# A change to a kernel

A Trainium2 kernel in raw Bass. Each change is traced through the code before it is run; then its result is given, and at the end why.

## The inputs

From the reference program:

~~~python
kernel_name = 'mk_adj_resnorm_d1_adj_r2_fb7ef5'
~~~

The reference program's inputs, by name, type and shape:

~~~text
x: float32 [128, 128, 384]
adj: float32 [128, 128, 128]
L0_gnn_Wl: float32 [2, 384, 384]
L0_gnn_bl: float32 [2, 384]
L0_gnn_Ws: float32 [2, 384, 384]
L0_gnn_bs: float32 [2, 384]
L0_gnn_Wr: float32 [2, 384, 384]
L0_gnn_br: float32 [2, 384]
L0_gnn_ln_w: float32 [2, 384]
L0_gnn_ln_b: float32 [2, 384]
~~~

## The kernel

This version passes the check below. Parts that the changes do not touch are left out, as marked.

~~~python
from contextlib import ExitStack
import concourse.bass as bass
from concourse import mybir
F32 = mybir.dt.float32
F32R = mybir.dt.float32r
ALU = mybir.AluOpType
ACT = mybir.ActivationFunctionType
AX = mybir.AxisListType
P = 128
B = 32
UP, LOW, SELF = range(3)
HI, LO = range(2)
TERMS = [(HI, HI), (LO, HI), (HI, LO)]
NEGMAX, EXPSUM, ADJSUM, DENOM, DIAG, COLS = range(6)
ATTN_EPS = 1e-10
GNN_EPS = 1e-12
OUT_EPS = 1e-5
MOST = 3.4e38
def graph_block(nc: bass.Bass, xT: bass.AP, x: bass.AP, adj: bass.AP, WT: bass.AP, bias: bass.AP,
# ... lines 20 to 30 stand in the diff
        def bank(name, shape):
            return ctx.enter_context(nc.psum_tensor(name, shape, F32))
        def sem(name):
            return ctx.enter_context(nc.semaphore(name))
        w_raw = sb("w_raw", [P, 2, 3, C, D])
        w = sb("w", [P, 2, 3, 2, C, D], F32R)
        bias_all = sb("bias_all", [P, 2, 3, D])
        gain1 = sb("gain1", [P, C])
        shift1 = sb("shift1", [P, C])
        gain2 = sb("gain2", [P, D])
        shift2 = sb("shift2", [P, D])
        ident = sb("ident", [P, P])
        ident_r = sb("ident_r", [P, P], F32R)
        sides = sb("sides", [P, 2, P])
        neg_half = sb("neg_half", [P, 1])
        xt_raw = sb("xt_raw", [P, 2, C, N])
        xn = sb("xn", [P, 2, D])
        adj_tile = [sb("adj_layer1", [P, 2, N]), sb("adj_layer2", [P, 2, N])]
        hT = [sb("hT_layer1", [P, 2, 2, C, N], F32R), sb("hT_layer2", [P, 2, 2, C, N], F32R)]
        cross = [sb(f"cross{k}", [P, N], F32R) for k in (1, 2)]
        U = [sb(f"scores{k}", [P, N]) for k in (1, 2)]
        A = [sb(f"attn{k}", [P, N]) for k in (1, 2)]
# ... lines 53 to 60 stand in the diff
        proj_split = [sb(f"proj_split{k}", [P, 2, 2, D], F32R) for k in (1, 2)]
        gathered = sb("gathered", [P, D])
        normed = sb("normed", [P, D])
        stats6 = sb("stats6", [P, 3, 6])
        rows = [sb(f"rows{k}", [P, 2, COLS]) for k in (1, 2)]
        y = sb("y", [P, D])
        moments = sb("moments", [P, 3, 2])
        neg_mean = sb("neg_mean", [P, 3])
        eps_units = [sb(f"eps_units{k}", [P, 2]) for k in (1, 2)]
        veps = sb("veps", [P, 3])
        rstd = sb("rstd", [P, 3])
        nbias = sb("nbias", [P, 3])
        o = sb("o", [P, 2, D])
        p_proj = bank("p_proj", [P, 3, 512])
        p_gather = [bank("p_gather1", [P, 512]), bank("p_gather2", [P, 512])]
        p_score = [bank("p_score1", [P, 4, N]), bank("p_score2", [P, 4, N])]
        E = [p_score[0][:, 2, :], p_score[1][:, 2, :]]
# ... lines 78 to 85 stand in the diff
        s_w = [[sem(f"s_w{k}_{name}") for name in ("up", "low", "self")] for k in (1, 2)]
        s_bias = [sem("s_bias1"), sem("s_bias2")]
        s_const = sem("s_const")
        s_xt = [sem("s_xt_even"), sem("s_xt_odd")]
# ... lines 90 to 97 stand in the diff
        s_ident_r = sem("s_ident_r")
        s_ident_p = sem("s_ident_p")
        s_w_hi = [[sem(f"s_w_hi{k}_{name}") for name in ("up", "low", "self")] for k in (1, 2)]
        s_w_lo = [sem("s_w_lo1"), sem("s_w_lo2")]
        def per_layer(name):
            return [sem(f"{name}1"), sem(f"{name}2")]
        s_hi = per_layer("s_hi")
        s_lo = per_layer("s_lo")
        s_parts = per_layer("s_parts")
        s_score = per_layer("s_score")
        s_cross = per_layer("s_cross")
        s_negmax = per_layer("s_negmax")
# ... lines 110 to 116 stand in the diff
        s_side = per_layer("s_side")
        s_side_hi = per_layer("s_side_hi")
        s_side_lo = per_layer("s_side_lo")
        s_proj = per_layer("s_proj")
        s_self = per_layer("s_self")
        s_biased = per_layer("s_biased")
        s_self_biased = per_layer("s_self_biased")
        s_proj_hi = per_layer("s_proj_hi")
        s_proj_lo = per_layer("s_proj_lo")
        s_gather = per_layer("s_gather")
        s_whole = per_layer("s_whole")
        s_stats = per_layer("s_stats")
        s_moments = per_layer("s_moments")
        s_veps = per_layer("s_veps")
        s_rstd = per_layer("s_rstd")
        s_nbias = sem("s_nbias")
        s_normed = sem("s_normed")
        s_rows_blocks = sem("s_rows_blocks")
        s_normedT = sem("s_normedT")
        s_relu = sem("s_relu")
        s_scaled = sem("s_scaled")
        s_shifted = sem("s_shifted")
        s_y = sem("s_y")
        s_y_stats = sem("s_y_stats")
        s_y_moments = sem("s_y_moments")
        s_y_rstd = sem("s_y_rstd")
        s_y_nbias = sem("s_y_nbias")
        s_y_veps = sem("s_y_veps")
        s_o = sem("s_o")
        def live(i, b):
            return not isinstance(i, int) or 0 <= b < G
        def done(eng, s, b):
            if not isinstance(b, int) or b >= 0:
                eng.wait_ge(s, b + 1)
# ... lines 151 to 167 stand in the diff
            eng.wait_ge(s, count)
        def low_projections(op, eng, k, b):
            done(eng, s_proj_hi[k], b)
# ... lines 171 to 177 stand in the diff
            for i in range(FIRST):
                iteration(i, i % 2)
            with eng.Fori(FIRST, LAST - UNROLL + 1, UNROLL) as i:
                for n in range(UNROLL):
                    iteration(i + n, n % 2)
            for i in range(LAST, END):
                iteration(i, i % 2)
        def col(tile, slot, k):
            return tile[:, slot, k:k + 1]
        block = ctx.enter_context(nc.Block())
        @block.sync
        def _(sp):
            for b in (0, 1, 2):
                if b == 2:
                    done(sp, s_lo[0], 0)
                sp.dma_start(xt_raw[:, b % 2], xT[b]).then_inc(s_xt[b % 2], 16)
                if b == 0:
                    for which in range(3):
                        sp.dma_start(w_raw[:, 0, which], WT[0, :, which]).then_inc(s_w[0][which], 16)
                if b < 2:
                    sp.dma_start(adj_tile[0][:, b], adj[b]).then_inc(s_adj[0][b], 16)
                if b == 1:
                    sp.dma_start(bias_all[:, 0], bias[0].partition_broadcast(P)).then_inc(s_bias[0], 16)
                    for which in range(3):
                        sp.dma_start(w_raw[:, 1, which], WT[1, :, which]).then_inc(s_w[1][which], 16)
                    sp.dma_start(bias_all[:, 1], bias[1].partition_broadcast(P)).then_inc(s_bias[1], 16)
                    sp.dma_start(gain1[:], gain_cols).then_inc(s_const, 16)
# ... lines 205 to 259 stand in the diff
        @block.tensor
        def _(pe):
            def score_step(k, slot, n):
                return nc.tensor.matmul(p_score[k][:, HI:LO + 1, :], hT[k][:, slot, HI, n, :],
                                        hT[k][:, slot, HI:LO + 1, n, :], start=(n == 0), stop=(n == C - 1))
            def project_step(k, slot, which, n):
                c, (mv, st) = n // 3, TERMS[n % 3]
                return nc.tensor.matmul(p_proj[:, which, 0:D], hT[k][:, slot, st, c, :],
                                        w[:, k, which, mv, c, :], start=(n == 0), stop=(n == 8))
            def project_and_score(i, k, b, slot, other, b_other, slot_other, b_before, first, last_part,
# ... lines 270 to 274 left out
                for n in range(18):
                    if project:
                        if isinstance(b, int) and b == 0 and n % 3 == 0:
                            pe.wait_ge(s_w_lo[k], n // 3 + 1)
                        last = project_step(k, slot, UP + n // 9, n % 9)
                    if score and n == first:
                        done(pe, s_lo[other], b_other)
                        done(pe, s_diag[other], b_other - 1)
                    if score and n >= first and (n - first) % 2 == 0 and (n - first) // 2 < C:
                        step = score_step(other, slot_other, (n - first) // 2)
                        if (n - first) // 2 == C - 1:
                            step.then_inc(s_parts[other], 1)
                    if b_gather is not None and n == 16:
                        gather(k, b_gather)
                    if score and n == last_part:
                        done(pe, s_cross[other], b_other)
                        nc.tensor.matmul(p_score[other][:, HI, :], cross[other][:], ident_r[:], start=False,
# ... lines 292 to 299 stand in the diff
                        pe.wait_ge(s_w_lo[k], 3 * C)
                    for n in range(9):
                        last = project_step(k, slot, SELF, n)
                    last.then_inc(s_self[k], 1)
            def gather(k, b):
                done(pe, s_side_lo[k], b)
                done(pe, s_proj_lo[k], b)
                done(pe, s_whole[0] if k == 0 else s_y, b - 1)
                for side in (UP, LOW):
                    for n, (mv, st) in enumerate(TERMS):
                        last = nc.tensor.matmul(p_gather[k][:, 0:D], AT_split[k][:, st, side, :],
                                                proj_split[k][:, mv, side, :],
                                                start=(side == UP and n == 0), stop=(side == LOW and n == 2))
                last.then_inc(s_gather[k], 1)
# ... lines 314 to 342 stand in the diff
                done(dve, s_whole[k], b)
                nc.vector.bn_stats(stats6[:, k], ctx_rows[k]).then_inc(s_stats[k], 1)
                done_apart(dve, s_stats[k], b)
                nc.vector.bn_aggr(moments[:, k], stats6[:, k]).then_inc(s_moments[k], 1)
            def row_variance(k, b, slot):
                done(dve, s_moments[k], b)
                done(dve, s_denom2[k], b)
                return nc.vector.tensor_scalar(veps[:, k:k + 1], eps_units[k][:, slot:slot + 1], GNN_EPS,
                                               moments[:, k, 1:2], ALU.mult, ALU.add)
            def normalise_layer1(i, q):
                row_moments(0, i - 1, q)
                row_variance(0, i - 1, q)
# ... lines 355 to 361 stand in the diff
                                               op1=ALU.mult).then_inc(s_scaled, 1)
            def output_rows(i, p):
                b = i - 4
                done(dve, s_rstd[1], b)
                done(dve, s_scaled, b)
                nc.vector.scalar_tensor_tensor(out=ctx_rows[1], in0=ctx_rows[1], scalar=rstd[:, 1:2],
                                               in1=shift2[:], op0=ALU.mult, op1=ALU.add).then_inc(s_shifted, 1)
                done(dve, s_shifted, b)
                moved(dve, s_xn, b, p)
                done(dve, s_o, b - 1)
                nc.vector.scalar_tensor_tensor(out=y[:], in0=ctx_rows[1], scalar=0.0,
                                               in1=xn[:, p, :], op0=ALU.max,
                                               op1=ALU.add).then_inc(s_y, 1)
                done(dve, s_y, b)
                nc.vector.bn_stats(stats6[:, 2], y[:]).then_inc(s_y_stats, 1)
                done_apart(dve, s_y_stats, b)
                nc.vector.bn_aggr(moments[:, 2], stats6[:, 2]).then_inc(s_y_moments, 1)
                done(dve, s_y_moments, b)
                nc.vector.tensor_scalar(veps[:, 2:3], moments[:, 2, 1:2], OUT_EPS, None, ALU.add)
                nc.vector.tensor_scalar(neg_mean[:, 2:3], moments[:, 2, 0:1], -1.0, None,
                                        ALU.mult).then_inc(s_y_veps, 1)
            def low_rows(b, slot):
                done(dve, s_hi[1], b)
                nc.vector.tensor_tensor(hT[1][:, slot, LO], relu_T, hT[1][:, slot, HI].bitcast(F32),
                                        ALU.subtract).then_inc(s_lo[1], 1)
            def add_bias(k, b, sides_too):
                if isinstance(b, int) and b == 0:
                    dve.wait_ge(s_bias[k], 16)
                if sides_too:
                    done(dve, s_proj[k], b)
                    nc.vector.tensor_tensor(proj[k][:, UP:LOW + 1, :], p_proj[:, UP:LOW + 1, 0:D],
                                            bias_all[:, k, UP:LOW + 1, :], ALU.add).then_inc(s_biased[k], 1)
                else:
                    done(dve, s_self[k], b)
                    nc.vector.tensor_tensor(proj[k][:, SELF, :], p_proj[:, SELF, 0:D],
                                            bias_all[:, k, SELF, :], ALU.add).then_inc(s_self_biased[k], 1)
            def scaled_scores(k, b, slot):
# ... lines 399 to 419 stand in the diff
                dve.wait_ge(s_w_hi[k][which], 1)
                nc.vector.tensor_tensor(w[:, k, which, LO], w_raw[:, k, which],
                                        w[:, k, which, HI].bitcast(F32), ALU.subtract).then_inc(s_w_lo[k], C)
# ... lines 423 to 428 left out
            for c in range(C):
# ... lines 430 to 432 left out
                                        w[:, 0, UP, HI, c].bitcast(F32), ALU.subtract).then_inc(s_w_lo[0], 1)
            low_weights(0, LOW)
# ... lines 435 to 489 stand in the diff
        @block.scalar
        def _(act):
            def cross_scores(k, b):
                done(act, s_parts[k], b)
                nc.scalar.activation(cross[k][:], p_score[k][:, LO, :], ACT.Copy).then_inc(s_cross[k], 1)
            def exponentials(k, b, slot):
                done(act, s_negmax[k], b)
                nc.scalar.activation(E[k], U[k][:], ACT.Exp, bias=col(rows[k], slot, NEGMAX),
                                     scale=-1.0, accum_out=col(rows[k], slot, EXPSUM)).then_inc(s_exp[k], 1)
            def high_sides(k, b):
                done(act, s_side[k], b)
                done(act, s_gather[k], b - 1)
                nc.scalar.activation(AT_split[k][:, HI], AT[k][:], ACT.Copy).then_inc(s_side_hi[k], 1)
            def high_projections(k, b):
                done(act, s_biased[k], b)
                nc.scalar.activation(proj_split[k][:, HI], proj[k][:, UP:LOW + 1, :],
                                     ACT.Copy).then_inc(s_proj_hi[k], 1)
            def normalise(which, rows_in, rows_out, s_rows):
# ... lines 508 to 521 stand in the diff
                                                bias=shift1[:, c:c + 1], scale=gain1[:, c:c + 1])
                last.then_inc(s_relu, 1)
# ... lines 524 to 533 stand in the diff
                nc.scalar.activation(hT[0][:, slot, HI], xt_raw[:, slot], ACT.Copy).then_inc(s_hi[0], 1)
            def high_weights(k, which):
# ... lines 536 to 538 left out
            high_input(0, 0)
            cross_scores(0, 0)
# ... lines 541 to 579 stand in the diff
                if isinstance(i, int) and i == 1:
                    high_weights(1, SELF)
# ... lines 582 to 590 stand in the diff
                nc.gpsimd.tensor_tensor(AT_split[k][:, LO], AT[k][:], AT_split[k][:, HI].bitcast(F32),
                                        ALU.subtract).then_inc(s_side_lo[k], 1)
# ... lines 593 to 595 left out
            def negative_bias(which):
                return nc.gpsimd.tensor_tensor(nbias[:, which:which + 1], neg_mean[:, which:which + 1],
                                               rstd[:, which:which + 1], ALU.mult)
            def deviation_layer1(b):
                done(pool, s_veps[0], b)
# ... lines 601 to 603 left out
            def deviation_layer2(b):
                done(pool, s_veps[1], b)
                reciprocal_root(1).then_inc(s_rstd[1], 1)
            def deviation_output(b):
                done(pool, s_y_veps, b)
# ... lines 609 to 621 stand in the diff
                                        ALU.subtract).then_inc(s_lo[0], 1)
            nc.gpsimd.memset(ident[:], 0.0).then_inc(s_setup, 1)
            nc.gpsimd.memset(sides[:], 1.0).then_inc(s_setup, 1)
# ... lines 625 to 628 left out
            nc.gpsimd.affine_select(out=sides[:, UP, :], in_=sides[:, UP, :], compare_op=ALU.is_gt, fill=0.0,
                                    base=0, pattern=[[-1, P]], channel_multiplier=1).then_inc(s_setup, 1)
            nc.gpsimd.affine_select(out=sides[:, LOW, :], in_=sides[:, LOW, :], compare_op=ALU.is_gt,
                                    fill=0.0, base=0, pattern=[[1, P]],
# ... lines 633 to 674 stand in the diff
    import concourse.bacc as bacc
    from concourse.bass_utils import run_bass_kernel_spmd
    G, N, D = x.shape
    C = D // P
    W = np.stack([L0_gnn_Wl, L0_gnn_Wr, L0_gnn_Ws], axis=1)
    W = W.reshape(2, 3, D, C, P).transpose(0, 4, 1, 3, 2)
    arrays = {
        "xT": np.asarray(x).reshape(G, N, C, P).transpose(0, 3, 2, 1),
        "x": x,
        "adj": adj,
        "WT": W,
        "bias": np.stack([L0_gnn_bl, L0_gnn_br, L0_gnn_bs], axis=1),
        "gain_cols": np.asarray(L0_gnn_ln_w)[0].reshape(C, P).T,
        "shift_cols": np.asarray(L0_gnn_ln_b)[0].reshape(C, P).T,
# ... lines 689 to 693 left out
    args = [nc.dram_tensor(name, a.shape, mybir.dt.from_np(a.dtype), kind="ExternalInput").ap()
# ... lines 695 to 699 left out
~~~

## The check

Each version is built for the chip and then run in the instruction-level simulator with its race detector on. The run must end, and the outputs must be finite and agree with the reference within bounds. A version can fail by a data race, a semaphore race, a deadlock, NaN or inf, wrong values, a read of memory that it has not written, or a refusal by the build. The simulator fills memory that was never written with NaN and refuses most reads of bytes that still belong to an earlier tile.

## Change 1, to the kernel above

~~~diff
--- before.py
+++ after.py
@@ -20,11 +20,11 @@
                 gain_cols: bass.AP, shift_cols: bass.AP, gain_row: bass.AP, shift_row: bass.AP, out: bass.AP):
     G, N, D = x.shape
     C = D // P
-    assert N == P and D == C * P and G % 4 == 0 and G >= 12
+    assert N == P and D == C * P and G % 4 == 0 and G >= 16
     SCALE = float(D) ** -0.5
-    FIRST, LAST = 4, G - 4
+    FIRST, LAST = 8, G - 4
     UNROLL = 4
-    END = G + 4
+    END = G + 5
     with ExitStack() as ctx:
         def sb(name, shape, dtype=F32):
             return ctx.enter_context(nc.sbuf_tensor(name, shape, dtype))
@@ -53,8 +53,8 @@
         diag_scratch = [sb(f"diag_scratch{k}", [P, N]) for k in (1, 2)]
         AT = [sb(f"attnT{k}", [P, 2, N]) for k in (1, 2)]
         AT_split = [sb(f"attnT_split{k}", [P, 2, 2, N], F32R) for k in (1, 2)]
-        A_blocks = [sb(f"attn_blocks{k}", [P, N]) for k in (1, 2)]
-        AT_whole = [sb(f"attnT_whole{k}", [P, N]) for k in (1, 2)]
+        A_blocks = sb("attn_blocks", [P, 2, 2, N])
+        AT_whole = sb("attnT_whole", [P, 2, N])
         rows_blocks = sb("rows_blocks", [P, D])
         rowsT = sb("rowsT", [P, C, N])
         proj = [sb(f"proj{k}", [P, 3, D]) for k in (1, 2)]
@@ -78,8 +78,7 @@
         p_rows = bank("p_rows", [P, 4, N])
         p_attnT = p_rows[:, 3, :]
         ident_p = [p_score[0][:, 3, :], p_score[1][:, 3, :]]
-        attn_mem = [[nc.dram_tensor(f"attn_mem{k}_{slot}", (P, N), F32, kind="Internal").ap()
-                     for slot in range(2)] for k in (1, 2)]
+        attn_mem = [nc.dram_tensor(f"attn_mem_{slot}", (P, 2, N), F32, kind="Internal").ap() for slot in range(2)]
         rows_mem = [nc.dram_tensor(f"rows_mem_{slot}", (P, D), F32, kind="Internal").ap() for slot in range(2)]
         ctx_rows = [gathered[:], p_gather[1][:, 0:D]]
         relu_T = p_rows[:, 0:C, :]
@@ -90,8 +89,8 @@
         s_xn = [sem("s_xn_even"), sem("s_xn_odd")]
         s_adj = [[sem("s_adj1_even"), sem("s_adj1_odd")], [sem("s_adj2_even"), sem("s_adj2_odd")]]
         s_out = [sem("s_out_even"), sem("s_out_odd")]
-        s_attn_out = [[sem(f"s_attn_out{k}_{name}") for name in ("even", "odd")] for k in (1, 2)]
-        s_attn_in = [[sem(f"s_attn_in{k}_{name}") for name in ("even", "odd")] for k in (1, 2)]
+        s_attn_out = [sem("s_attn_out_even"), sem("s_attn_out_odd")]
+        s_attn_in = [sem("s_attn_in_even"), sem("s_attn_in_odd")]
         s_rows_out = [sem("s_rows_out_even"), sem("s_rows_out_odd")]
         s_rows_in = [sem("s_rows_in_even"), sem("s_rows_in_odd")]
         s_setup = sem("s_setup")
@@ -110,7 +109,6 @@
         s_exp = per_layer("s_exp")
         s_attn = per_layer("s_attn")
         s_diag = per_layer("s_diag")
-        s_denom = per_layer("s_denom")
         s_denom2 = per_layer("s_denom2")
         s_attn_blocks = per_layer("s_attn_blocks")
         s_attnT = sem("s_attnT")
@@ -151,17 +149,16 @@
         def moved(eng, pair, b, slot):
             if not isinstance(b, int) or b >= 0:
                 eng.wait_ge(pair[slot], (b - slot) * 8 + 16)
-        def moved_and_done(eng, pair, b, slot, s):
-            count, moves = b, (b - slot) * 8 + 16
-            if not isinstance(b, int):
-                count, moves = eng.snap(count), eng.snap(moves)
-            if not isinstance(b, int) or b >= 1:
-                eng.wait_ge(s, count)
-            eng.wait_ge(pair[slot], moves)
-        def gathered_in(eng, pair, b, slot):
-            eng.wait_ge(pair[slot], (b - slot) * 32 + 64)
-        def direct(i, b):
+        def attn_moves(i, slot):
+            return (i - slot) * 8 + 16
+        def direct(i, k, b):
+            return isinstance(i, int) and (b == 0 if k == 0 else G - 2 <= b < G)
+        def direct_rows(i, b):
             return isinstance(i, int) and b == G - 1
+        def attn_layers(i):
+            first = 0 if live(i, i + 1) and not direct(i, 0, i + 1) else 1
+            last = 2 if live(i, i - 3) and not direct(i, 1, i - 3) else 1
+            return first, last
         def done_apart(eng, s, b):
             count = b + 1 if isinstance(b, int) else eng.snap(b + 1)
             eng.wait_ge(s_setup, 5)
@@ -171,7 +168,7 @@
             op.tensor_tensor(proj_split[k][:, LO], proj[k][:, UP:LOW + 1, :],
                              proj_split[k][:, HI].bitcast(F32), ALU.subtract).then_inc(s_proj_lo[k], 1)
         def last_graph(i):
-            return isinstance(i, int) and i == G + 1
+            return isinstance(i, int) and i == G + 2
         def by_vector(i, k, b):
             return isinstance(i, int) and (0 <= b < 2 if k == 0 else G - 2 <= b < G)
         def run(eng, iteration):
@@ -205,55 +202,73 @@
                     sp.dma_start(shift1[:], shift_cols).then_inc(s_const, 16)
                     sp.dma_start(gain2[:], gain_row.partition_broadcast(P)).then_inc(s_const, 16)
                     sp.dma_start(shift2[:], shift_row.partition_broadcast(P)).then_inc(s_const, 16)
-            def store_attn(k, b, slot):
-                done(sp, s_attn_blocks[k], b)
-                sp.dma_start(attn_mem[k][slot], A_blocks[k][:]).then_inc(s_attn_out[k][slot], 16)
-            def load_attn(k, b, slot):
-                moved_and_done(sp, s_attn_out[k], b, slot, s_side[k])
-                blocks = attn_mem[k][slot].rearrange("(r a) (s b) -> s a r b", a=B, b=B)
+            def store_attn(i, slot):
+                first, last = attn_layers(i)
+                blocks1, blocks2 = i + 1, i - 2
+                if not isinstance(i, int):
+                    blocks1, blocks2 = sp.snap(blocks1), sp.snap(blocks2)
+                if first == 0:
+                    sp.wait_ge(s_attn_blocks[0], blocks1)
+                if last == 2:
+                    sp.wait_ge(s_attn_blocks[1], blocks2)
+                if first < last:
+                    sp.dma_start(attn_mem[slot][:, first:last], A_blocks[:, slot, first:last]).then_inc(
+                        s_attn_out[slot], 16)
+            def load_attn(i, slot):
+                first, last = attn_layers(i)
+                if first == last:
+                    return
+                moves, cut1, cut2 = attn_moves(i, slot), i + 1, i - 3
+                if not isinstance(i, int):
+                    moves, cut1, cut2 = sp.snap(moves), sp.snap(cut1), sp.snap(cut2)
+                sp.wait_ge(s_attn_out[slot], moves)
+                if first == 0:
+                    sp.wait_ge(s_side[0], cut1)
+                if last == 2 and (not isinstance(i, int) or i >= 4):
+                    sp.wait_ge(s_side[1], cut2)
+                blocks = attn_mem[slot].rearrange("(r a) k (s b) -> s a k r b", a=B, b=B)
                 for s in range(4):
-                    sp.dma_start(AT_whole[k][s * B:(s + 1) * B, :].rearrange("a (r b) -> a r b", b=B),
-                                 blocks[s]).then_inc(s_attn_in[k][slot], 16)
+                    sp.dma_start(AT_whole[s * B:(s + 1) * B, first:last, :].rearrange("a k (r b) -> a k r b", b=B),
+                                 blocks[s][:, first:last]).then_inc(s_attn_in[slot], 16)
             def store_rows(b, slot):
                 done(sp, s_rows_blocks, b)
                 sp.dma_start(rows_mem[slot], rows_blocks[:]).then_inc(s_rows_out[slot], 16)
             def load_rows(b, slot):
-                moved_and_done(sp, s_rows_out, b, slot, s_relu)
+                moves, read = (b - slot) * 8 + 16, b
+                if not isinstance(b, int):
+                    moves, read = sp.snap(moves), sp.snap(read)
+                sp.wait_ge(s_rows_out[slot], moves)
+                if not isinstance(b, int) or b >= 1:
+                    sp.wait_ge(s_relu, read)
                 blocks = rows_mem[slot].rearrange("(r a) (c s b) -> s a c r b", a=B, b=B, c=C)
                 for s in range(4):
                     sp.dma_start(rowsT[s * B:(s + 1) * B, :, :].rearrange("a c (r b) -> a c r b", b=B),
                                  blocks[s]).then_inc(s_rows_in[slot], 16)
-            store_attn(0, 0, 0)
+            done(sp, s_diag[0], 0)
             sp.dma_start(adj_tile[0][:, 0], adj[2]).then_inc(s_adj[0][0], 16)
             def iteration(i, p):
                 q = 1 - p
-                if live(i, i):
-                    load_attn(0, i, p)
                 if live(i, i + 3):
                     done(sp, s_lo[0], i + 1)
                     sp.dma_start(xt_raw[:, q], xT[i + 3]).then_inc(s_xt[q], 16)
-                if live(i, i - 1) and not direct(i, i - 1):
+                if live(i, i - 1):
+                    done(sp, s_attn[1], i - 3)
+                    sp.dma_start(adj_tile[1][:, q], adj[i - 1]).then_inc(s_adj[1][q], 16)
+                if live(i, i - 1) and not direct_rows(i, i - 1):
                     store_rows(i - 1, q)
-                if live(i, i - 2) and not direct(i, i - 2):
-                    store_attn(1, i - 2, p)
-                if live(i, i - 1) and not direct(i, i - 1):
+                store_attn(i, p)
+                if live(i, i - 3):
+                    done(sp, s_y, i - 5)
+                    sp.dma_start(xn[:, q], x[i - 3]).then_inc(s_xn[q], 16)
+                if live(i, i - 1) and not direct_rows(i, i - 1):
                     load_rows(i - 1, q)
-                if live(i, i):
-                    done(sp, s_attn[1], i - 2)
-                    sp.dma_start(adj_tile[1][:, p], adj[i]).then_inc(s_adj[1][p], 16)
-                if live(i, i - 2):
-                    done(sp, s_y, i - 4)
-                    sp.dma_start(xn[:, p], x[i - 2]).then_inc(s_xn[p], 16)
-                if live(i, i - 2) and not direct(i, i - 2):
-                    load_attn(1, i - 2, p)
+                load_attn(i, p)
                 if live(i, i + 3):
                     done(sp, s_attn[0], i + 1)
                     sp.dma_start(adj_tile[0][:, q], adj[i + 3]).then_inc(s_adj[0][q], 16)
-                if live(i, i + 1):
-                    store_attn(0, i + 1, q)
-                if live(i, i - 4):
-                    done(sp, s_o, i - 4)
-                    sp.dma_start(out[i - 4], o[:, p]).then_inc(s_out[p], 16)
+                if live(i, i - 5):
+                    done(sp, s_o, i - 5)
+                    sp.dma_start(out[i - 5], o[:, q]).then_inc(s_out[q], 16)
             run(sp, iteration)
             moved(sp, s_out, G - 2, 0)
             moved(sp, s_out, G - 1, 1)
@@ -292,8 +307,10 @@
                                          stop=True, skip_group_check=True).then_inc(s_score[other], 1)
                 if project:
                     last.then_inc(s_proj[k], 1)
-                    if k == 1 and direct(i, b):
+                    if direct(i, k, b):
                         done(pe, s_attn[k], b)
+                        if k == 1:
+                            done(pe, s_lo[1], G - 1)
                         nc.tensor.transpose(p_attnT, A[k][:], ident[:]).then_inc(s_attnT, 1)
                     done(pe, s_self_biased[before], b_last)
                     if isinstance(b, int) and b == 0:
@@ -314,29 +331,33 @@
             pe.wait_ge(s_setup, 5)
             pe.wait_ge(s_ident_r, 1)
             pe.wait_ge(s_ident_p, 2)
-            project_and_score(-1, 1, -3, 1, 0, 0, 0, -1, 0, 14)
+            project_and_score(-1, 1, -4, 1, 0, 0, 0, -1, 0, 14)
             def iteration(i, p):
                 q = 1 - p
                 if last_graph(i):
-                    project_and_score(i, 1, i - 2, p, 1, i - 2, p, i, 0, 14, i - 3)
+                    project_and_score(i, 1, i - 3, q, 1, G, 0, i, 0, 14, i - 4)
                     return
-                project_and_score(i, 0, i, p, 1, i - 2, p, i - 3, 4, 16)
-                if live(i, i - 3):
-                    gather(1, i - 3)
-                if live(i, i - 1) and direct(i, i - 1):
+                late = isinstance(i, int) and (i == 0 or i >= G)
+                first, last_part = (10, 17) if late else (0, 14)
+                project_and_score(i, 0, i, p, 0, i + 1, q, i - 4, first, last_part)
+                if live(i, i - 4):
+                    gather(1, i - 4)
+                project_and_score(i, 1, i - 3, q, 1, i - 2, p, i, first, last_part)
+                if live(i, i - 1) and direct_rows(i, i - 1):
                     done(pe, s_normed, i - 1)
+                    done(pe, s_lo[1], i - 2)
                     for c in range(C):
                         last = nc.tensor.transpose(relu_T[:, c, :], normed[:, c * P:(c + 1) * P], ident[:])
                     last.then_inc(s_normedT, 1)
-                project_and_score(i, 1, i - 2, p, 0, i + 1, q, i, 0, 8)
                 if live(i, i):
                     gather(0, i)
             run(pe, iteration)
         @block.vector
         def _(dve):
             def row_moments(k, b, slot):
+                done(dve, s_self_biased[k], b)
+                done(dve, s_diag[k], b)
                 done(dve, s_gather[k], b)
-                done(dve, s_diag[k], b)
                 nc.vector.scalar_tensor_tensor(
                     out=ctx_rows[k], in0=proj[k][:, SELF, :], scalar=col(rows[k], slot, DIAG),
                     in1=p_gather[k][:, 0:D], op0=ALU.mult, op1=ALU.add).then_inc(s_whole[k], 1)
@@ -355,7 +376,7 @@
                 nc.vector.tensor_scalar(neg_mean[:, 0:1], moments[:, 0, 0:1], -1.0, None,
                                         ALU.mult).then_inc(s_veps[0], 1)
             def centre_layer2(i):
-                if isinstance(i, int) and i == 3:
+                if isinstance(i, int) and i == 4:
                     dve.wait_ge(s_const, 64)
                 nc.vector.scalar_tensor_tensor(out=ctx_rows[1], in0=ctx_rows[1], scalar=moments[:, 1, 0:1],
                                                in1=gain2[:], op0=ALU.subtract,
@@ -399,21 +420,23 @@
                 nc.vector.tensor_tensor_reduce(U[k][:], p_score[k][:, HI, :], cross[k][:].bitcast(F32), -SCALE,
                                                MOST, ALU.add, ALU.min,
                                                col(rows[k], slot, NEGMAX)).then_inc(s_negmax[k], 1)
-            def mask(k, b, slot, apart=False):
+            def mask(i, k, b, slot):
                 done(dve, s_exp[k], b)
                 moved(dve, s_adj[k], b, slot)
                 nc.vector.tensor_tensor_reduce(A[k][:], E[k], adj_tile[k][:, slot, :], 1.0, 0.0, ALU.mult,
                                                ALU.add, col(rows[k], slot, ADJSUM)).then_inc(s_attn[k], 1)
                 done(dve, s_attn[k], b)
-                if not apart:
-                    nc.vector.transpose(A_blocks[k][:], A[k][:]).then_inc(s_attn_blocks[k], 1)
+                if not direct(i, k, b):
+                    nc.vector.transpose(A_blocks[:, 1 - slot, k], A[k][:]).then_inc(s_attn_blocks[k], 1)
+            def diagonal(k, b, slot):
+                done(dve, s_attn[k], b)
                 nc.vector.tensor_tensor_reduce(diag_scratch[k][:], A[k][:], ident_p[k], 1.0, 0.0, ALU.mult,
                                                ALU.add, col(rows[k], slot, DIAG)).then_inc(s_diag[k], 1)
             def block_rows(b):
                 done(dve, s_normed, b)
                 nc.vector.transpose(rows_blocks[:], normed[:]).then_inc(s_rows_blocks, 1)
             def cut_sides(k, b):
-                done(dve, s_attnT, 0)
+                done(dve, s_attnT, 0 if k == 0 else b - G + 3)
                 nc.vector.tensor_tensor(AT[k][:], p_attnT.unsqueeze(1).broadcast_to([P, 2, N]), sides[:],
                                         ALU.mult).then_inc(s_side[k], 1)
             def low_weights(k, which):
@@ -435,55 +458,59 @@
             done(dve, s_score[0], 0)
             scaled_scores(0, 0, 0)
             low_weights(0, SELF)
-            mask(0, 0, 0)
+            mask(0, 0, 0, 0)
+            diagonal(0, 0, 0)
             def iteration(i, p):
                 q = 1 - p
                 if live(i, i - 1):
                     normalise_layer1(i, q)
-                if live(i, i - 4):
-                    output_rows(i, p)
-                if last_graph(i):
-                    add_bias(1, i - 2, True)
                 if live(i, i - 2):
-                    done(dve, s_score[1], i - 2)
-                if live(i, i - 1) and not direct(i, i - 1):
-                    block_rows(i - 1)
-                if live(i, i - 2):
-                    scaled_scores(1, i - 2, p)
+                    low_rows(i - 2, p)
+                if live(i, i - 3):
+                    mask(i, 1, i - 3, q)
+                if live(i, i + 1):
+                    done(dve, s_score[0], i + 1)
+                if live(i, i - 3):
+                    diagonal(1, i - 3, q)
+                if live(i, i + 1):
+                    scaled_scores(0, i + 1, q)
                 if live(i, i):
                     add_bias(0, i, True)
-                if live(i, i - 2):
-                    mask(1, i - 2, p, direct(i, i - 2))
+                if live(i, i) and direct(i, 0, i):
+                    cut_sides(0, i)
+                if live(i, i - 1) and not direct_rows(i, i - 1):
+                    block_rows(i - 1)
+                if live(i, i + 1):
+                    mask(i, 0, i + 1, q)
+                    diagonal(0, i + 1, q)
                 if live(i, i):
                     add_bias(0, i, False)
                 if by_vector(i, 0, i):
                     low_projections(nc.vector, dve, 0, i)
                 if isinstance(i, int) and i == 1:
                     low_weights(1, LOW)
-                if live(i, i - 1) and direct(i, i - 1):
-                    low_rows(i - 1, q)
                 if last_graph(i):
-                    cut_sides(1, i - 2)
-                if live(i, i - 3):
-                    row_moments(1, i - 3, q)
-                if live(i, i + 1):
-                    done(dve, s_score[0], i + 1)
-                if live(i, i - 3):
-                    row_variance(1, i - 3, q).then_inc(s_veps[1], 1)
-                if live(i, i + 1):
-                    scaled_scores(0, i + 1, q)
-                if live(i, i - 3):
+                    add_bias(1, i - 3, True)
+                    cut_sides(1, i - 3)
+                    add_bias(1, i - 3, False)
+                    low_projections(nc.vector, dve, 1, i - 3)
+                if live(i, i - 4):
+                    row_moments(1, i - 4, p)
+                    row_variance(1, i - 4, p).then_inc(s_veps[1], 1)
                     centre_layer2(i)
-                if live(i, i + 1):
-                    mask(0, i + 1, q)
-                if live(i, i - 2) and not last_graph(i):
-                    add_bias(1, i - 2, True)
-                if live(i, i - 1) and not direct(i, i - 1):
-                    low_rows(i - 1, q)
+                    output_rows(i, p)
                 if live(i, i - 2):
-                    add_bias(1, i - 2, False)
-                if by_vector(i, 1, i - 2):
-                    low_projections(nc.vector, dve, 1, i - 2)
+                    done(dve, s_score[1], i - 2)
+                if live(i, i - 3) and not last_graph(i):
+                    add_bias(1, i - 3, True)
+                if live(i, i - 2):
+                    scaled_scores(1, i - 2, p)
+                if live(i, i - 3) and not last_graph(i):
+                    if direct(i, 1, i - 3):
+                        cut_sides(1, i - 3)
+                    add_bias(1, i - 3, False)
+                    if by_vector(i, 1, i - 3):
+                        low_projections(nc.vector, dve, 1, i - 3)
                 if isinstance(i, int) and i < 2:
                     low_weights(1, UP if i == 0 else SELF)
             run(dve, iteration)
@@ -508,14 +535,14 @@
                 nc.scalar.activation(rows_out, rows_in, ACT.Identity, bias=nbias[:, which:which + 1],
                                      scale=rstd[:, which:which + 1]).then_inc(s_rows, 1)
             def relu_rows(i, b, slot):
-                if isinstance(i, int) and i == 1:
+                if isinstance(i, int) and b == 0:
                     act.wait_ge(s_const, 64)
                 done(act, s_lo[1], b - 1)
-                if direct(i, b):
+                if direct_rows(i, b):
                     done(act, s_normedT, 0)
                     rows_in = relu_T
                 else:
-                    gathered_in(act, s_rows_in, b, slot)
+                    act.wait_ge(s_rows_in[slot], (b - slot) * 32 + 64)
                     rows_in = rowsT[:]
                 for c in range(C):
                     last = nc.scalar.activation(relu_T[:, c, :], rows_in[:, c, :], ACT.Relu,
@@ -524,10 +551,14 @@
                 done(act, s_relu, b)
                 done(act, s_self[1], b - 2)
                 nc.scalar.activation(hT[1][:, slot, HI], relu_T, ACT.Copy).then_inc(s_hi[1], 1)
-            def finish(i, p):
-                moved(act, s_out, i - 6, p)
-                done(act, s_y_nbias, i - 4)
-                normalise(2, y[:], o[:, p, :], s_o)
+            def squared_denominators(k, b, slot):
+                done(act, s_attn[k], b)
+                nc.scalar.activation(eps_units[k][:, slot:slot + 1], col(rows[k], slot, EXPSUM), ACT.Square,
+                                     bias=col(rows[k], slot, ADJSUM), scale=ATTN_EPS).then_inc(s_denom2[k], 1)
+            def finish(i, q):
+                moved(act, s_out, i - 7, q)
+                done(act, s_y_nbias, i - 5)
+                normalise(2, y[:], o[:, q, :], s_o)
             def high_input(b, slot):
                 moved(act, s_xt, b, slot)
                 done(act, s_self[0], b - 2)
@@ -541,39 +572,41 @@
             high_weights(0, LOW)
             high_weights(0, SELF)
             exponentials(0, 0, 0)
+            squared_denominators(0, 0, 0)
             def iteration(i, p):
                 q = 1 - p
+                if isinstance(i, int) and i == 0:
+                    high_input(1, 1)
+                if live(i, i - 2):
+                    relu_rows(i, i - 2, p)
                 if live(i, i + 1):
-                    high_input(i + 1, q)
-                if live(i, i - 3) and not direct(i, i - 3):
-                    high_sides(1, i - 3)
-                if live(i, i - 2) and not last_graph(i):
-                    cross_scores(1, i - 2)
+                    cross_scores(0, i + 1)
+                if live(i, i - 4):
+                    high_sides(1, i - 4)
                 if live(i, i - 1):
                     done(act, s_nbias, i - 1)
-                    if not direct(i, i - 1):
+                    if not direct_rows(i, i - 1):
                         done(act, s_rows_blocks, i - 2)
                     normalise(0, gathered[:], normed[:], s_normed)
-                if live(i, i - 1) and direct(i, i - 1):
-                    relu_rows(i, i - 1, q)
-                if live(i, i - 2) and last_graph(i):
-                    cross_scores(1, i - 2)
-                if live(i, i - 2):
-                    exponentials(1, i - 2, p)
+                if live(i, i + 1):
+                    exponentials(0, i + 1, q)
                 if live(i, i):
                     high_sides(0, i)
                     high_projections(0, i)
-                if live(i, i - 4):
-                    finish(i, p)
+                if live(i, i + 2):
+                    high_input(i + 2, p)
                 if live(i, i + 1):
-                    cross_scores(0, i + 1)
-                    exponentials(0, i + 1, q)
-                if live(i, i - 1) and not direct(i, i - 1):
-                    relu_rows(i, i - 1, q)
+                    squared_denominators(0, i + 1, q)
+                if live(i, i - 3):
+                    squared_denominators(1, i - 3, q)
+                if live(i, i - 5):
+                    finish(i, q)
                 if live(i, i - 2):
-                    high_projections(1, i - 2)
-                if live(i, i - 2) and direct(i, i - 2):
-                    high_sides(1, i - 2)
+                    cross_scores(1, i - 2)
+                if live(i, i - 3):
+                    high_projections(1, i - 3)
+                if live(i, i - 2):
+                    exponentials(1, i - 2, p)
                 if isinstance(i, int) and i == 0:
                     high_weights(1, UP)
                     high_weights(1, LOW)
@@ -582,9 +615,8 @@
             run(act, iteration)
         @block.gpsimd
         def _(pool):
-            def cut_sides(k, b, slot):
-                gathered_in(pool, s_attn_in[k], b, slot)
-                nc.gpsimd.tensor_tensor(AT[k][:], AT_whole[k][:].unsqueeze(1).broadcast_to([P, 2, N]), sides[:],
+            def cut_sides(k, b):
+                nc.gpsimd.tensor_tensor(AT[k][:], AT_whole[:, k].unsqueeze(1).broadcast_to([P, 2, N]), sides[:],
                                         ALU.mult).then_inc(s_side[k], 1)
             def low_sides(k, b):
                 done(pool, s_side_hi[k], b)
@@ -609,13 +641,6 @@
                 reciprocal_root(2).then_inc(s_y_rstd, 1)
                 done(pool, s_y_rstd, b)
                 negative_bias(2).then_inc(s_y_nbias, 1)
-            def denominator(k, b, slot):
-                r = rows[k]
-                nc.gpsimd.tensor_scalar(col(r, slot, DENOM), col(r, slot, EXPSUM), ATTN_EPS,
-                                        col(r, slot, ADJSUM), ALU.mult, ALU.add).then_inc(s_denom[k], 1)
-                done(pool, s_denom[k], b)
-                nc.gpsimd.tensor_tensor(eps_units[k][:, slot:slot + 1], col(r, slot, DENOM),
-                                        col(r, slot, DENOM), ALU.mult).then_inc(s_denom2[k], 1)
             def low_input(b, slot):
                 done(pool, s_hi[0], b)
                 nc.gpsimd.tensor_tensor(hT[0][:, slot, LO], xt_raw[:, slot], hT[0][:, slot, HI].bitcast(F32),
@@ -633,42 +658,32 @@
                                     channel_multiplier=-1).then_inc(s_setup, 1)
             pool.wait_ge(s_setup, 5)
             low_input(0, 0)
-            done(pool, s_attn[0], 0)
-            denominator(0, 0, 0)
             def iteration(i, p):
                 q = 1 - p
-                if live(i, i - 3):
-                    if not direct(i, i - 3):
-                        low_sides(1, i - 3)
+                if isinstance(i, int) and i == 0:
+                    low_input(1, 1)
+                if live(i, i - 4) and not by_vector(i, 1, i - 4):
+                    low_projections(nc.gpsimd, pool, 1, i - 4)
+                if attn_layers(i - 1)[0] < attn_layers(i - 1)[1]:
+                    pool.wait_ge(s_attn_in[q], attn_moves(i - 1, q) * 4)
+                if live(i, i - 4) and not direct(i, 1, i - 4):
+                    cut_sides(1, i - 4)
                 if live(i, i - 1):
                     deviation_layer1(i - 1)
-                if live(i, i - 3) and not by_vector(i, 1, i - 3):
-                    low_projections(nc.gpsimd, pool, 1, i - 3)
-                if live(i, i):
-                    cut_sides(0, i, p)
-                if live(i, i + 1):
-                    low_input(i + 1, q)
-                if live(i, i - 2):
-                    done(pool, s_attn[1], i - 2)
+                if live(i, i - 4):
+                    low_sides(1, i - 4)
+                if live(i, i) and not direct(i, 0, i):
+                    cut_sides(0, i)
+                if live(i, i - 5):
+                    deviation_output(i - 5)
                 if live(i, i):
                     low_sides(0, i)
-                if live(i, i - 4):
-                    deviation_output(i - 4)
-                if live(i, i - 2):
-                    denominator(1, i - 2, p)
                 if live(i, i) and not by_vector(i, 0, i):
                     low_projections(nc.gpsimd, pool, 0, i)
-                if live(i, i - 3):
-                    deviation_layer2(i - 3)
-                if live(i, i + 1):
-                    done(pool, s_attn[0], i + 1)
-                if live(i, i - 2):
-                    if direct(i, i - 2):
-                        low_sides(1, i - 2)
-                    else:
-                        cut_sides(1, i - 2, p)
-                if live(i, i + 1):
-                    denominator(0, i + 1, q)
+                if live(i, i - 4):
+                    deviation_layer2(i - 4)
+                if live(i, i + 2):
+                    low_input(i + 2, p)
             run(pool, iteration)
 def kernel(x, adj, L0_gnn_Wl, L0_gnn_bl, L0_gnn_Ws, L0_gnn_bs, L0_gnn_Wr, L0_gnn_br, L0_gnn_ln_w, L0_gnn_ln_b):
     import numpy as np
~~~

### Trace

1. Hunks in order.
 - Constants: G >= 16, FIRST 8, END G+5.
 - `A_blocks` becomes [P,2,2,N] and `AT_whole` [P,2,N]; one `attn_mem` per slot holds both layers.
 - `s_attn_out` and `s_attn_in` become one pair each; `s_denom` goes.
 - Helpers: `attn_moves`, `direct(i, k, b)`, `direct_rows`, `attn_layers`; `last_graph` is now i == G+2.
 - Sync: joint store and load, layer-2 work one trip later.
 - Tensor: transposes of A for graph 0 of layer 1 and graphs G-2, G-1 of layer 2; new score order.
 - Vector: split `mask`/`diagonal`, new iteration order with a last-graph block.
 - Scalar: `squared_denominators`, new order.
 - GpSimd: `denominator` removed, new order.

2. Which trips store? For i=0, graph 1 of layer 1 is stored (first=0) and i-3 is dead, so last=1. For i=G-1, first=1 and last=2. For i=G, graph G-3 is stored. For i=G+1, G-2 is direct, so the store is empty. Hence every i from 0 to G stores once. `attn_moves` gives 16, 16, 32, 32, matching one 16 per slot per two trips. Loads give 64 each, and GpSimd's `attn_moves(i - 1, q) * 4` is 64, 64, 128: consistent.

3. Do the block counts match? Graph 0 of layer 1 makes no block, so graph i+1 brings `s_attn_blocks[0]` to i+1, as waited. Layer 2 graph i-3 brings i-2, as waited. `A_blocks[:, 1 - slot, k]` with slot q writes index p, and the store reads `A_blocks[:, slot]` with slot p.

4. Can trip i+2 overwrite `A_blocks[:, p]` while store i reads it? Vector starts trip i+2 with `normalise_layer1`, which waits for `s_gather[0]` of graph i+1. That gather needs the cut of i+1, which needs load i, which waits for store i's 16. Closed.

5. Is `AT_whole` reused safely? Load i waits for `s_side[0]` >= i+1, meaning graphs 0..i are cut, and for `s_side[1]` >= i-3, meaning layer-2 graphs 0..i-4. GpSimd cuts exactly those in trip i from load i-1. `s_side[0]` takes its first increment from Vector and later ones from GpSimd; GpSimd's second cannot occur before load 0, which itself waited for 1. No ambiguous count arises.

6. `squared_denominators`: Square(1e-10·EXPSUM + ADJSUM) with a pointer bias is a legal ACTIVATE, since the Trainium skill (ScalarE: Activation LUTs) gives func(scale·in + bias). ADJSUM is ordered by `done(act, s_attn[k], b)`, and EXPSUM through `s_exp`, which `mask` awaited. The next writer of an ADJSUM slot comes after `row_variance`, which waits for `s_denom2`. Nothing open.

7. PSUM bank of `p_rows`: at i=G+1 the tensor engine transposes A of G-2 after `done(pe, s_lo[1], G - 1)`, so ScalarE's relu and Vector's `low_rows` are over. At G=16 that is `s_lo[1]` >= 16. The transpose for G-1 at i=G+2 waits for `s_attn[1]` of G-1, written by `mask` after Vector's cut of G-2 in program order, that cut being awaited by chain through its own `s_attnT` >= 2. `b - G + 3` gives 1 for G-2, so a wait of 2, and 2 for G-1, so 3. The bank closes. `p_score` is protected by `done(pe, s_diag[other], b_other - 1)`.

8. Trip i=G+2, AT and AT_split: Vector's `cut_sides(1, G-1)` rewrites AT[1] while ScalarE and GpSimd still split G-2 in the same trip? The tensor engine does `gather(k, b_gather)` at n == 16 with b_gather = G-2, waiting for `s_side_lo[1]`, before the transpose that raises `s_attnT` to 3. So both reads are over. `proj_split[1]` is likewise rewritten only after `s_proj`, raised after that gather in matmul order, which the TensorE page states is also completion order.

9. Trip i=G+2 on Vector, in order, with G=16 and i=18:
 - `add_bias(1, i - 3, True)` graph 15, writes proj[1] UP and LOW.
 - `cut_sides(1, i - 3)`.
 - `add_bias(1, i - 3, False)` graph 15: `proj[k][:, SELF, :]` = p_proj SELF + bias.
 - `low_projections(nc.vector, dve, 1, i - 3)`.
 - then, `live(i, i - 4)`: `row_moments(1, i - 4, p)` graph 14.
 Which graph's SELF does `row_moments` read? Its `in0=proj[k][:, SELF, :]`, and `proj` is `sb(f"proj{k}", [P, 3, D])`, with no slot dimension.

10. Check against an ordinary trip, i=17: `row_moments(1, 13)` runs first, and only later does `add_bias(1, 14, False)` write SELF. So graph 14's SELF lies in proj[1] at the start of trip 18 and is not read until that trip's `row_moments`. In trip 18 graph 15's SELF replaces it first. The wait `done(dve, s_self_biased[k], b)` with b=14 is satisfied by count 15, and 16 has been reached already; it does not protect against overwriting. In the removed code the last graph's `add_bias(1, i - 2, False)` stood after `row_moments(1, i - 3, q)`, so this hazard is new.

11. Could something stop Vector before the overwrite, turning this into a hang? `add_bias(1, 15, False)` needs `s_self[1]` of 15, from the SELF steps after `done(pe, s_self_biased[before], b_last)`. The lines defining `before` and `b_last` are left out, so that wait is not settled. The n == 16 gather of graph 14 needs `s_side_lo[1]`, `s_proj_lo[1]` of 14 (Vector, trip 17) and `s_y` of 13 (Vector, trip 17), all available. `low_projections` needs ScalarE's `high_projections(1, 15)`, preceded there by `finish` of graph 13, whose chain is independent of Vector's trip 18. No cycle shows. Overwrite and read are ordered on one queue with waits in between (`s_proj_hi`, `s_gather`), so no race is reported there.

12. Size of the error: for graph G-2 the term DIAG·SELF uses graph G-1's projection. E is exp of score minus row maximum, and a row's own score is usually the largest, so DIAG is near 1 wherever adj has a self-loop. LayerNorm, relu and the residual keep it finite but wrong in many rows. Inputs are not printed, so only an all-zero adj diagonal would hide it.

13. Remaining places: output DMA `o[:, q]` for i-5 has matching parity; `xn[:, q]` for i-3 is read as slot p for i-4 a trip later; the load's four-dimensional pattern steps partitions only in dim 0. These close.

14. Weighing: the one certain fault is the last-graph block placed before `row_moments(1, i - 4, p)`, overwriting proj[1] SELF of G-2 on every schedule. The forecast is a run that ends, with finite output for graph G-2 that disagrees with the reference.

Verdict before the run: it gives wrong values (chance of passing: 6 in 100).

### Result

The version failed with a data race.

~~~text
RaceCondition: Single-core race (core 0)
READ(proj2) without proper synchronization with prior op WRITE(proj2) which is DVE instruction #4602, but this READ is only synchronized with DVE instructions through #4600.
Prior Instruction I-3262 : DVE TensorTensor wait:S[s_self2]>=128 out=[dt.float32@proj2_set+768:[[1152, 128], [1, 384]]] in=[dt.float32@p_proj_set+1024:[[1536, 128], [1, 384]], dt.float32@bias_all_set+1920:[[2304, 128], [1, 384]]] op=AluOpType.add  update:S[s_self_biased2]++1
Current Instruction I-3268 : DVE TensorScalarPtr wait:S[s_gather2]>=127 out=[dt.float32@p_gather2_set:[[512, 128], [1, 384]]] in=[dt.float32@proj2_set+768:[[1152, 128], [1, 384]], dt.float32@rows2_set+4:[[10, 128], [1, 1]], dt.float32@p_gather2_set:[[512, 128], [1, 384]]] op0=AluOpType.mult reverse0=False op1=AluOpType.add reverse1=False apply_transpose=False is_tensor_scalar_addr=False is_scalar_tensor_tensor=True is_tensor_tensor_scan=False negate_second_output=False  update:S[s_whole2]++1
  Fi
~~~

## Trying a fix

Steps 9 and 10 found this fault. I-3262 waits `s_self2` >= 128, hence graph 127's SELF write; I-3268 waits `s_gather2` >= 127, hence `row_moments` of graph 126. The detector reports DVE #4602 against #4600 as unsynchronized. The write must follow the read.

~~~diff
--- before.py
+++ after.py
@@ -493,5 +493,4 @@
                     add_bias(1, i - 3, True)
                     cut_sides(1, i - 3)
-                    add_bias(1, i - 3, False)
                     low_projections(nc.vector, dve, 1, i - 3)
                 if live(i, i - 4):
@@ -500,4 +499,6 @@
                     centre_layer2(i)
                     output_rows(i, p)
+                    if last_graph(i):
+                        add_bias(1, i - 3, False)
                 if live(i, i - 2):
                     done(dve, s_score[1], i - 2)
~~~

Graph G-2's `row_moments` now reads SELF first, and its own wait on `s_whole` orders the later overwrite, as in ordinary trips. Graph G-1's SELF is still written before trip G+3 reads it, and no semaphore count changes. In the printed lines neither gather nor `low_projections` waits for this SELF. The remaining risk is a second fault in the last trips or in the values, which the race hid. Chance of passing: 88 in 100.

The patched version passed the check.

The run confirms that the misplaced SELF write was the only fault the check met; the patched version was not run on a chip. The patch cures the fault and keeps the change. That write now also stands behind `output_rows`, though a place right after `row_moments` would do. The first try's "against #4600" is loose: #4600 is the last DVE instruction that the read is synchronized with. No other printed place shows the slip.

## Why change 1 failed

Program order on one engine does not make a read after a write safe: the rule comes from the message, and the Trainium skill's page on VectorE agrees. `low_projections` waits through `s_proj_hi` on `s_biased`, raised before the SELF write, so it covers nothing. Before the change, `done(dve, s_whole[k], b)` inside `row_moments` finished the read first. A chip would be harmed (not run): one SELF slot holds the wrong graph, even with an added wait.

The trace in hindsight. Step 11 went wrong. Steps 9 and 10 found the right write, read and order, but step 11 says they are "ordered on one queue with waits in between (`s_proj_hi`, `s_gather`), so no race is reported there". It never asked whether those increments come after the SELF write. `high_projections` does `done(act, s_biased[k], b)`, an increment from before it, and the gather belongs to the earlier graph.

Step 10 had the deciding numbers at its G=16: a wait of 15 against a write that makes 16. It took "16 has been reached already" from issue order. Read as completion, a wait of 15 proves nothing about the sixteenth increment. Step 14 carries the error on: it forecast a run that ends with wrong values, and the check failed with a data race.

Step 7 also argues one point badly: a wait on `s_attnT` orders a transpose before the cut, not that cut before the next transpose. The gather's `s_side_lo` wait, given in step 8, does order the two.

The wrong-graph values of step 12 would come from the same misplacement; the failing run showed only the race, and the patched version passed the check of values.

To carry over. When a reordering puts a write ahead of a read of the same unslotted buffer on one engine, first ask whether the read should see that write at all. If it should, trace the waits between them to their increments: unless an explicit drain of that engine stands between the two, at least one must come from that write or be ordered after it. A wait for count b+1 does not cover the write that makes b+2.
